# A change to a kernel

A Trainium2 kernel in raw Bass. Each change is traced through the code before it is run; then its result is given, and at the end why.

## The inputs

From the reference program:

~~~python
kernel_name = 'mk_early_fusion_d1_tok_img256_r4_47b9ef'
~~~

The reference program's inputs, by name, type and shape:

~~~text
x: float32 [2, 64, 64, 64]
txt: float32 [2, 77, 64]
L0_tok_conv1_w: float32 [16, 64]
L0_tok_conv1_b: float32 [16]
L0_tok_bn_gamma: float32 [16]
L0_tok_bn_beta: float32 [16]
L0_tok_bn_mean: float32 [16]
L0_tok_bn_var: float32 [16]
L0_tok_conv2_w: float32 [9, 16]
L0_tok_conv2_b: float32 [9]
L0_attn_kw1: float32 [64, 64]
L0_attn_kb1: float32 [64]
L0_attn_kw2: float32 [32, 64]
L0_attn_kb2: float32 [32]
L0_attn_qw1: float32 [64, 64]
L0_attn_qb1: float32 [64]
L0_attn_qw2: float32 [32, 64]
L0_attn_qb2: float32 [32]
L0_attn_vw: float32 [64, 64]
L0_attn_vb: float32 [64]
L0_ffn_hl_w: float32 [4, 16, 64]
L0_ffn_hl_b: float32 [4, 16]
L0_ffn_wq: float32 [4, 4, 16, 16]
L0_ffn_wk: float32 [4, 16, 16]
L0_ffn_wv: float32 [4, 16, 16]
L0_ffn_gate_w: float32 [4, 4, 64]
L0_ffn_gate_b: float32 [4, 4]
L0_ffn_ln_g: float32 [16]
L0_ffn_ln_b: float32 [16]
L0_ffn_fc1_w: float32 [16, 16]
L0_ffn_fc1_b: float32 [16]
L0_ffn_fc2_w: float32 [16, 16]
L0_ffn_fc2_b: float32 [16]
L0_ffn_fnorm_g: float32 [16]
L0_ffn_fnorm_b: float32 [16]
L0_ffn_fgate_w: float32 [4, 64]
~~~

## The kernel

This version passes the check below. Parts that the changes do not touch are left out, as marked.

~~~python
import numpy as np
import concourse.bass as bass
from concourse import mybir
from contextlib import ExitStack
BATCH, CH, ROWS, COLS, TEXT = 2, 64, 64, 64, 77
FEAT = 64
IMAGE = CH * ROWS
TOKENS = IMAGE + TEXT
P = 128
TILES = -(-TOKENS // P)
PADDED = TILES * P
TAPS = 9
REDUCED = 16
PHASES = 32
NH, NE, HD = 4, 4, 16
HEADS = BATCH * NH
TURNS = HEADS
BN_EPS, LN_EPS, FFN_EPS = 1e-5, 1e-5, 1e-8
BANK = 512
CHUNKS = [(c, min(BANK, PADDED - c)) for c in range(0, PADDED, BANK)]
# ... lines 21 to 27 stand in the diff
    ("fc2_b", P), ("fn_g", HD), ("fn_b", HD), ("fgate", 8),
    ("ident", P), ("keep", P), ("neg_s", P), ("neg_t", P), ("inv_norm", TILES), ("phase", 3),
]
AT, _n = {}, 0
for _name, _w in WIDTHS:
    AT[_name] = (_n, _n + _w)
    _n += _w
PACKED = _n
def build(nc, x, txt, packed, out):
    fp32, bf16 = mybir.dt.float32, mybir.dt.bfloat16
    ALU, ACT, AX = mybir.AluOpType, mybir.ActivationFunctionType, mybir.AxisListType
    top = ExitStack()
    def sem(name):
        return top.enter_context(nc.semaphore(name))
    tokens_dram = nc.dram_tensor("tokens_scratch", [BATCH, IMAGE, FEAT], fp32, kind="Internal").ap()
    keys_dram = nc.dram_tensor("keys_scratch", [3, P + HD, PADDED], bf16, kind="Internal").ap()
    queries_dram = nc.dram_tensor("queries_scratch", [3, P + HD, NE, PADDED], bf16, kind="Internal").ap()
    with top:
        def sb(stack, name, shape, dt=fp32):
            return stack.enter_context(nc.sbuf_tensor(name, shape, dt))
        def pb(stack, name, shape, dt=fp32):
            return stack.enter_context(nc.psum_tensor(name, shape, dt))
        con = sb(top, "con", [P, PACKED])
        hid = sb(top, "hid", [P, TILES, BATCH * FEAT])
        def const(name, p0=0, p1=P, c0=0, c1=None):
            a, b = AT[name]
            return con[p0:p1, a + c0:(b if c1 is None else a + c1)]
        class Chain:
            def __init__(self, name):
                self.sem, self.n = sem(name), 0
            def __call__(self, eng, ins):
                self.n += 1
                ins.then_inc(self.sem, 1)
                eng.wait_ge(self.sem, self.n)
        def normalise_vector(dve, chain, data, cent, work, stat, groups, width, eps, squares, centred, varred, rooted):
            def wide(s):
                return s.unsqueeze(2).to_broadcast([P, groups, width])
            chain(dve, nc.vector.tensor_reduce(stat[:, 0, 0:groups], data, AX.X, ALU.add))
            chain(dve, nc.vector.tensor_scalar(stat[:, 0, 0:groups], stat[:, 0, 0:groups], 1.0 / width, None, ALU.mult))
            chain(dve, nc.vector.tensor_tensor(cent, data, wide(stat[:, 0, 0:groups]), ALU.subtract))
            nc.vector.tensor_scalar(stat[:, 3, 0:1], stat[:, 0, 0:1], 0.0, None, ALU.mult).then_inc(centred, 1)
            dve.wait_ge(squares, 1)
            chain(dve, nc.vector.tensor_reduce(stat[:, 1, 0:groups], work, AX.X, ALU.add))
            nc.vector.tensor_scalar(stat[:, 1, 0:groups], stat[:, 1, 0:groups], 1.0 / width, eps, ALU.mult, ALU.add)\
                .then_inc(varred, 1)
            dve.wait_ge(rooted, 1)
            chain(dve, nc.vector.reciprocal(stat[:, 2, 0:groups], stat[:, 2, 0:groups]))
            chain(dve, nc.vector.tensor_tensor(cent, cent, wide(stat[:, 2, 0:groups]), ALU.mult))
        def normalise_scalar(act, cent, work, stat, groups, squares, centred, varred, rooted):
            act.wait_ge(centred, 1)
            nc.scalar.activation(work, cent, ACT.Square).then_inc(squares, 1)
            act.wait_ge(varred, 1)
            nc.scalar.activation(stat[:, 2, 0:groups], stat[:, 1, 0:groups], ACT.Sqrt).then_inc(rooted, 1)
# ... lines 81 to 112 stand in the diff
                                     tokens_dram[b].rearrange("(i p) f -> p i f", p=P)).then_inc(hid_in, 16)
# ... lines 114 to 185 stand in the diff
            stat = sb(st, "stat", [P, 4, GROUPS])
            cent = sb(st, "cent", [P, TILES, HALF])
            work = sb(st, "work", [P, TILES, HALF])
            normT = sb(st, "normT", [P, PADDED])
            hkq = sb(st, "hkq", [P, 2, 2, BANK])
            feat = [sb(st, f"feat{k}", [P, PADDED]) for k in range(2)]
            fold_abs = [cent[:, :, :].rearrange("p i f -> p (i f)"), work[:, :, :].rearrange("p i f -> p (i f)")]
            ps = [pb(st, f"ps2_{k}", [P, BANK]) for k in range(8)]
            names = ("squares", "centred", "varred", "rooted")
            ln1 = [sem("ln1_" + n) for n in names]
            ln1_done, tr_mm, tr_done = sem("ln1_done"), sem("tr_mm"), sem("tr_done")
            l1_mm, l1_done, l2_mm, l2_done, abs_done, feat_done = (
                sem(n) for n in ("l1_mm", "l1_done", "l2_mm", "l2_done", "abs_done", "feat_done"))
            own = Chain("phase_vector")
            with nc.Block() as block:
                v3 = lambda a: a[:, :, :].rearrange("p i (b f) -> p (i b) f", b=BATCH)
                @block.vector
                def _(dve):
                    normalise_vector(dve, own, v3(hid), v3(cent), v3(work), stat, GROUPS, FEAT, LN_EPS, *ln1)
                    nc.vector.tensor_scalar(stat[:, 3, 0:1], stat[:, 0, 0:1], 0.0, None, ALU.mult).then_inc(ln1_done, 1)
                    for k in range(2):
                        dve.wait_ge(l2_done, 2 * len(CHUNKS))
                        nc.vector.scalar_tensor_tensor(fold_abs[k], feat[k][:, :], const("phase", 0, P, 0, 1), feat[k][:, :],
                                                       ALU.mult, ALU.max).then_inc(abs_done, 1)
                @block.tensor
                def _(pe):
                    pe.wait_ge(ln1_done, 1)
                    for c, (c0, w) in enumerate(CHUNKS):
                        if c >= 2:
                            pe.wait_ge(tr_done, c - 1)
                        for t in range(w // P):
                            last = nc.tensor.transpose(ps[c % 2][:, t * P:(t + 1) * P], cent[:, c0 // P + t, :], const("ident"))
                        last.then_inc(tr_mm, 1)
                    for c in range(len(CHUNKS) + 1):
                        if c < len(CHUNKS):
                            c0, w = CHUNKS[c]
                            pe.wait_ge(tr_done, c + 1)
                            for k, name in enumerate(("kw1", "qw1")):
# ... lines 224 to 228 left out
                        if c >= 1:
                            c0, w = CHUNKS[c - 1]
                            for k, name in enumerate(("kw2", "qw2")):
# ... lines 232 to 238 left out
                def _(act):
                    normalise_scalar(act, v3(cent), v3(work), stat, GROUPS, *ln1)
                    for c, (c0, w) in enumerate(CHUNKS):
                        act.wait_ge(tr_mm, c + 1)
                        nc.scalar.activation(normT[:, c0:c0 + w], ps[c % 2][:, 0:w], ACT.Copy).then_inc(tr_done, 1)
                    for c in range(len(CHUNKS) + 1):
                        if c < len(CHUNKS):
                            c0, w = CHUNKS[c]
                            for k, name in enumerate(("kb1", "qb1")):
# ... lines 248 to 260 left out
                    for k in range(2):
                        act.wait_ge(abs_done, k + 1)
                        nc.scalar.activation(feat[k][:, :], fold_abs[k], ACT.Sin, bias=const("phase", 0, P, 2, 3),
                                             scale=const("phase", 0, P, 1, 2)).then_inc(feat_done, 1)
# ... lines 265 to 268 left out
            v_mm, v_sb, kt_mm, kt_sb, a_mm, a_sb, m_mm, m_sb, o_mm, o_sb, st_zero = (
                sem(n) for n in ("v_mm", "v_sb", "kt_mm", "kt_sb", "a_mm", "a_sb", "m_mm", "m_sb", "o_mm", "o_sb", "st_zero"))
            ps_v, ps_kt, ps_a, ps_m, ps_o = ps[0], ps[1], (ps[2], ps[3]), (ps[4], ps[7]), (ps[5], ps[6])
            with nc.Block() as block:
                @block.tensor
                def _(pe):
                    for i in range(TILES + 1):
# ... lines 276 to 287 left out
                        if i >= 1:
# ... lines 289 to 292 left out
                            else:
                                pe.wait_ge(m_sb, BATCH * j)
# ... lines 295 to 300 left out
                            for b in range(BATCH):
                                f = slice(b * FEAT, (b + 1) * FEAT)
                                last = nc.tensor.matmul(o[:, f], att[:, j % 2, b, :], val[:, j % 2, f], start=False, stop=(b == 1))
                            last.then_inc(o_mm, 1)
# ... lines 305 to 309 left out
                def _(act):
                    for i in range(TILES):
# ... lines 312 to 314 left out
                        nc.scalar.activation(keyT[:, i % 2, :], ps_kt[:, 0:P], ACT.Copy).then_inc(kt_sb, 1)
                @block.vector
                def _(dve):
                    for k in range(2):
                        nc.vector.memset(state[:, k, :], 0.0).then_inc(st_zero, 1)
                    for i in range(TILES + 1):
                        if i < TILES:
# ... lines 322 to 325 left out
                            nc.vector.tensor_tensor(val[:, i % 2, :], ps_v[:, 0:HALF], const("vb"), ALU.add).then_inc(v_sb, 1)
# ... lines 327 to 330 left out
                        if i >= 1:
                            j = i - 1
                            dve.wait_ge(o_mm, j + 1)
                            nc.vector.scalar_tensor_tensor(hid[:, j, :], ps_o[j % 2][:, 0:HALF], const("inv_norm", 0, P, j, j + 1),
                                                           hid[:, j, :], ALU.mult, ALU.add).then_inc(o_sb, 1)
                            if j < TILES - 1:
                                dve.wait_ge(m_mm, j + 1)
                                dve.wait_ge(m_sb, BATCH * j) if j else dve.wait_ge(st_zero, 2)
# ... lines 339 to 345 left out
        with ExitStack() as st:
# ... lines 347 to 352 left out
            rest = sb(st, "rest", [P, 3, BANK])
            ps = [pb(st, f"ps3_{k}", [P, BANK]) for k in range(8)]
            ln2 = [sem("ln2_" + n) for n in names]
            (ln2_done, tr2_mm, tr2_done, sx_mm, sx_done, sxt_mm, sxt_done, val_mm, val_done, val_zero, val_one,
             proj_mm, part1, rest1, part2, part3, part_out) = (sem(n) for n in (
# ... lines 358 to 363 left out
            with nc.Block() as block:
                @block.vector
                def _(dve):
                    normalise_vector(dve, own, v3(hid), v3(cent), v3(work), stat, GROUPS, FEAT, LN_EPS, *ln2)
                    nc.vector.tensor_scalar(stat[:, 3, 0:1], stat[:, 0, 0:1], 0.0, None, ALU.mult).then_inc(ln2_done, 1)
                    dve.wait_ge(val_one, HEADS)
                    for c, (c0, w) in enumerate(CHUNKS):
# ... lines 371 to 375 left out
                        for t in range(nt):
                            last = nc.vector.tensor_copy(
                                vals[:, :, c0 // P + t, 0:HD],
                                ps[2 + c % 2][:, t * P:(t + 1) * P].rearrange("p (h f) -> p h f", f=HD))
                        last.then_inc(val_done, 1)
                    for m in range(MATS):
                        for c, (c0, w) in enumerate(CHUNKS):
# ... lines 383 to 386 left out
                            nc.vector.scalar_tensor_tensor(rest[:, n % 3, 0:w], ps[4 + n % 4][:, 0:w], 1.0 if m == 0 else float(HD) ** 0.5,
                                                           part[:, m % 2, 0, c0:c0 + w], ALU.mult, ALU.subtract).then_inc(rest1, 1)
                @block.tensor
                def _(pe):
                    pe.wait_ge(ln2_done, 1)
                    for c, (c0, w) in enumerate(CHUNKS):
                        if c >= 2:
                            pe.wait_ge(tr2_done, c - 1)
                        for t in range(w // P):
                            last = nc.tensor.transpose(ps[c % 2][:, t * P:(t + 1) * P], cent[:, c0 // P + t, :], const("ident"))
                        last.then_inc(tr2_mm, 1)
# ... lines 398 to 403 left out
                    for c, (c0, w) in enumerate(CHUNKS):
# ... lines 405 to 407 left out
                        for t in range(w // P):
                            last = nc.tensor.transpose(ps[c % 2][:, t * P:(t + 1) * P], sxT[:, c0 + t * P:c0 + (t + 1) * P], const("ident"))
                        last.then_inc(sxt_mm, 1)
                        for t in range(w // P):
                            last = nc.tensor.matmul(ps[2 + c % 2][:, t * P:(t + 1) * P], sxT[:, c0 + t * P:c0 + (t + 1) * P], const("wv"),
                                                    start=True, stop=True)
                        last.then_inc(val_mm, 1)
# ... lines 415 to 422 left out
                def _(act):
                    normalise_scalar(act, v3(cent), v3(work), stat, GROUPS, *ln2)
                    act.wait_ge(ln2_done, 1)
                    for c, (c0, w) in enumerate(CHUNKS):
                        act.wait_ge(tr2_mm, c + 1)
                        nc.scalar.activation(normT[:, c0:c0 + w], ps[c % 2][:, 0:w], ACT.Copy).then_inc(tr2_done, 1)
                    act.wait_ge(tr2_mm, NC)
                    for c, (c0, w) in enumerate(CHUNKS):
                        act.wait_ge(sx_mm, c + 1)
                        nc.scalar.activation(sxT[:, c0:c0 + w], ps[2 + c % 2][:, 0:w], ACT.Identity, bias=const("hl_b")).then_inc(sx_done, 1)
                    for m in range(MATS):
                        if m >= 2:
                            act.wait_ge(part_out, 32 * (m - 1))
                        for c in range(NC + 1):
                            if c < NC:
# ... lines 438 to 440 left out
                                nc.scalar.activation(part[:, m % 2, 0, c0:c0 + w], ps[4 + n % 4][:, 0:w], ACT.Copy,
                                                     scale=1.0 if m == 0 else float(HD) ** 0.5).then_inc(part1, 1)
                            if c >= 1:
# ... lines 444 to 446 left out
                                nc.scalar.activation(part[:, m % 2, 1, c0:c0 + w], rest[:, n % 3, 0:w], ACT.Copy).then_inc(part2, 1)
                @block.gpsimd
                def _(pool):
# ... lines 450 to 453 left out
                    for m in range(MATS):
                        if m >= 2:
                            pool.wait_ge(part_out, 32 * (m - 1))
                        for c, (c0, w) in enumerate(CHUNKS):
                            n = m * NC + c
                            pool.wait_ge(part2, n + 1)
                            nc.gpsimd.tensor_tensor(part[:, m % 2, 2, c0:c0 + w], rest[:, n % 3, 0:w], part[:, m % 2, 1, c0:c0 + w],
                                                    ALU.subtract).then_inc(part3, 1)
                @block.sync
                def _(sp):
                    for m in range(MATS):
                        sp.wait_ge(part3, (m + 1) * NC)
                        dst = keys_dram if m == 0 else queries_dram[:, :, m - 1, :]
                        sp.dma_start(dst[:, 0:P, :].rearrange("a p t -> p a t"), part[:, m % 2, :, :]).then_inc(part_out, 16)
                        sp.dma_start(dst[:, P:P + HD, :].rearrange("a p t -> p a t"), part[0:HD, m % 2, :, :]).then_inc(part_out, 16)
                        sp.wait_ge(part_out, 32 * (m + 1))
        attn = sb(mid, "attn", [P, TILES, HEADS, NE * HD])
        K6 = 6 * HD
        KM = K6 + 3 * NE
# ... lines 473 to 476 left out
        with ExitStack() as st:
# ... lines 478 to 502 left out
            prep, head_go, head_done, heads_clear = sem("prep"), sem("head_go"), sem("head_done"), sem("heads_clear")
            k_in = [sem(f"k_in{k}") for k in range(3)]
            q_in = [sem(f"q_in{k}") for k in range(QSLOTS + 1)]
            turns, n_in = sem("turns"), sem("n_in")
            (v_in, qk_mm, exp_done, av_mm, av_read, fold_mm, divided, max_mm, max_read, row_max, split_a, split_b, split_c, max_split,
             bias_mm, bias_in, rec_done, sum_done) = loop_sems = [sem(n) for n in (
# ... lines 509 to 526 left out
            class Plan:
                def __init__(self, rows, with_weights):
# ... lines 529 to 544 left out
                    def bias(k):
# ... lines 546 to 590 left out
            with nc.Block() as block:
# ... lines 592 to 710 left out
                def _(dve):
                    def follow(plan, h):
                        for step in plan.steps:
# ... lines 714 to 745 left out
                            elif kind == "scale":
                                dve.wait_ge(rec_done, i + 1)
                                nc.vector.tensor_tensor(
                                    attn[:, i, bass.ds(h, 1), :].rearrange("p a (e f) -> p (a e) f", e=NE), fsum[:, :, 0:HD],
                                    rden[:, :].unsqueeze(2).to_broadcast([P, NE, HD]), ALU.mult).then_inc(divided, 1)
# ... lines 751 to 760 left out
                def _(pe):
                    def follow(plan, h):
                        if plan.weights:
                            pe.wait_ge(k_in[0], 48 * h + 48)
                        for step in plan.steps:
# ... lines 766 to 778 left out
                            if kind == "max":
# ... lines 780 to 790 left out
                                for a, (e, key0, w) in enumerate(max_items(i)[0][j]):
                                    for c in range(0, w, BANK):
# ... lines 793 to 795 left out
                                        last = nc.tensor.matmul(o, queries_of(i)[0:K6, e], source[0:K6, key0 + c:key0 + c + cw],
                                                                start=True, stop=not diag)
                                        if diag:
                                            last = nc.tensor.matmul(o[:, cw - P:cw], identb[:, :], negs[:, :], start=False, stop=True)
                                last.then_inc(max_mm, 1)
                            elif kind == "bias":
                                n = plan.order[(i, is_next)]
                                pe.wait_ge(max_split, n + 1)
                                for e in range(NE):
                                    last = nc.tensor.matmul(bank[K6:K6 + 32, e * P:(e + 1) * P], mpart[:, n % 2, e * 32:(e + 1) * 32],
                                                            identb[:, :], start=True, stop=True)
                                last.then_inc(bias_mm, 1)
                            elif kind == "score":
# ... lines 809 to 812 left out
                                last = nc.tensor.matmul(o, keys[0:KM, j * P:(j + 1) * P], queries_of(i)[0:KM], start=True, stop=(j < i))
                                if j == i:
                                    last = nc.tensor.matmul(o, identb[:, :], negt[:, :, :], start=False, stop=True)
                                last.then_inc(qk_mm, 1)
                            elif kind == "av":
# ... lines 818 to 822 left out
                                for jj in range(j, hi + 1):
                                    q = jj % 4
                                    last = nc.tensor.matmul(bank[32 * q:32 * q + 32, :], vhead[:, jj * 32:(jj + 1) * 32],
                                                            prob[:, nblock[(i, jj)] % NP, :], start=(jj < 4), stop=(jj + 4 > i))
                                last.then_inc(av_mm, 1)
                            elif kind == "fold":
                                pe.wait_ge(av_read, i + 1)
                                k = min(P, 32 * (i + 1))
                                for e in range(NE):
                                    last = nc.tensor.transpose(bank[:, e * P:e * P + k], osum[0:k, i % 2, e * P:(e + 1) * P],
                                                               const("ident", 0, k, 0, k))
                                last.then_inc(fold_mm, 1)
# ... lines 835 to 844 left out
        with ExitStack() as st:
# ... lines 846 to 858 left out
            (g_masked, gt_mm, gt_sb, gl_mm, g_sub, g_exp, fn_done, ft_mm, ft_sb, f1_mm, f1_relu, f1_done, f2_mm, fout_done, fo_mm, fo_sb,
             fg_mm, fg_sub, fg_exp, final, stored) = (sem(n) for n in (
                "g_masked", "gt_mm", "gt_sb", "gl_mm", "g_sub", "g_exp", "fn_done", "ft_mm", "ft_sb", "f1_mm", "f1_relu", "f1_done", "f2_mm",
                "fout_done", "fo_mm", "fo_sb", "fg_mm", "fg_sub", "fg_exp", "final", "stored"))
            f2_read = sem("f2_read")
            ln3 = [sem("ln3_" + n) for n in names]
            ln4 = [sem("ln4_" + n) for n in names]
# ... lines 866 to 872 left out
            with nc.Block() as block:
                @block.vector
                def _(dve):
# ... lines 876 to 889 left out
                    nc.vector.tensor_tensor(gate4, gate4, gsum[:, 0, :].unsqueeze(2).to_broadcast([P, G, NE]), ALU.subtract).then_inc(g_sub, 1)
# ... lines 891 to 908 left out
                    nc.vector.tensor_tensor(g16(mix), cent, broad(const("ln_b")), ALU.add).then_inc(fn_done, 1)
                    for c, (c0, w) in enumerate(CHUNKS):
                        dve.wait_ge(f1_relu, c + 1)
                        nc.vector.scalar_tensor_tensor(hT[:, c0:c0 + w], fT[:, c0:c0 + w], 0.0, hT[:, c0:c0 + w],
                                                       ALU.not_equal, ALU.mult).then_inc(f1_done, 1)
                    c3 = cent.rearrange("p (i g) d -> p i (g d)", i=TILES)
                    for c, (c0, w) in enumerate(CHUNKS):
# ... lines 916 to 918 left out
                        nc.vector.tensor_tensor(cc, ps[c % 2][:, 0:w].rearrange("p (i f) -> p i f", f=P),
                                                const("fc2_b").unsqueeze(1).to_broadcast([P, nt, P]), ALU.add).then_inc(f2_read, 1)
# ... lines 921 to 925 left out
                    nc.vector.tensor_tensor(g16(mix), cent, broad(const("fn_b")), ALU.add).then_inc(fout_done, 1)
# ... lines 927 to 937 left out
                    nc.vector.tensor_tensor(flat(mix), flat(mix), flat(hid), ALU.add).then_inc(final, 1)
                @block.tensor
                def _(pe):
                    pe.wait_ge(g_masked, 1)
                    for i in range(TILES + 1):
                        if i < TILES:
                            if i >= 2:
                                pe.wait_ge(gt_sb, i - 1)
                            for p in range(NE):
                                last = nc.tensor.transpose(ps[i % 2][:, p * P:(p + 1) * P], attn[:, i, 2 * p:2 * p + 2, :].rearrange("p h f -> p (h f)"), const("ident"))
                            last.then_inc(gt_mm, 1)
                        if i >= 1:
                            j = i - 1
                            pe.wait_ge(gt_sb, j + 1)
                            for p in range(NE):
                                c = 32 * (j % 16) + 8 * p
                                last = nc.tensor.matmul(ps[2 + j // 16][:, c:c + 8], gT[:, j % 2, p * P:(p + 1) * P],
                                                        const("gate", 0, P, 8 * (p % 2), 8 * (p % 2) + 8), start=True, stop=True)
                            last.then_inc(gl_mm, 1)
                    pe.wait_ge(fn_done, 1)
                    for c, (c0, w) in enumerate(CHUNKS):
                        if c >= 2:
                            pe.wait_ge(ft_sb, c - 1)
                        for t in range(w // P):
                            last = nc.tensor.transpose(ps[c % 2][:, t * P:(t + 1) * P], mix[:, c0 // P + t, :], const("ident"))
                        last.then_inc(ft_mm, 1)
# ... lines 964 to 968 left out
                    for c, (c0, w) in enumerate(CHUNKS):
# ... lines 970 to 972 left out
                        for t in range(w // P):
                            last = nc.tensor.matmul(ps[c % 2][:, t * P:(t + 1) * P], hT[:, c0 + t * P:c0 + (t + 1) * P], const("fc2"),
                                                    start=True, stop=True)
                        last.then_inc(f2_mm, 1)
                    pe.wait_ge(fout_done, 1)
                    for c, (c0, w) in enumerate(CHUNKS):
                        if c >= 2:
                            pe.wait_ge(fo_sb, c - 1)
                        for t in range(w // P):
                            last = nc.tensor.transpose(ps[c % 2][:, t * P:(t + 1) * P], mix[:, c0 // P + t, :], const("ident"))
                        last.then_inc(fo_mm, 1)
# ... lines 984 to 988 left out
                def _(act):
                    for i in range(TILES):
# ... lines 991 to 993 left out
                        nc.scalar.activation(gT[:, i % 2, :], ps[i % 2][:, :], ACT.Copy).then_inc(gt_sb, 1)
# ... lines 995 to 997 left out
                    for c, (c0, w) in enumerate(CHUNKS):
                        act.wait_ge(ft_mm, c + 1)
                        nc.scalar.activation(fT[:, c0:c0 + w], ps[c % 2][:, 0:w], ACT.Copy).then_inc(ft_sb, 1)
                    for c, (c0, w) in enumerate(CHUNKS):
                        act.wait_ge(f1_mm, c + 1)
                        nc.scalar.activation(hT[:, c0:c0 + w], ps[2 + c % 2][:, 0:w], ACT.Relu, bias=const("fc1_b")).then_inc(f1_relu, 1)
                    normalise_scalar(act, cent, work, stat, G, *ln4)
                    for c, (c0, w) in enumerate(CHUNKS):
                        act.wait_ge(fo_mm, c + 1)
                        nc.scalar.activation(fT[:, c0:c0 + w], ps[c % 2][:, 0:w], ACT.Copy).then_inc(fo_sb, 1)
                    act.wait_ge(fg_sub, 1)
                    nc.scalar.activation(gsum[:, 0, :], gsum[:, 0, :], ACT.Exp).then_inc(fg_exp, 1)
                @block.sync
                def _(sp):
                    sp.wait_ge(final, 1)
                    for b in range(BATCH):
                        f = slice(b * FEAT, (b + 1) * FEAT)
                        sp.dma_start(out[b, 0:IMAGE, :].rearrange("(i p) f -> p i f", p=P), mix[:, 0:TILES - 1, f]).then_inc(stored, 16)
                        sp.dma_start(out[b, IMAGE:TOKENS, :], mix[0:TEXT, TILES - 1, f]).then_inc(stored, 16)
                    sp.wait_ge(stored, 16 * 2 * BATCH)
def pack_constants(w):
    c = np.zeros((P, PACKED), np.float32)
    def put(name, array, p0=0, c0=0):
        a = AT[name][0] + c0
        c[p0:p0 + array.shape[0], a:a + array.shape[1]] = array
    def diagonal(name, block, copies, c0=0):
        for k in range(copies):
            put(name, block, k * block.shape[0], c0 + k * block.shape[1])
    def row(name, vector):
# ... lines 1027 to 1039 stand in the diff
        column(s + "b1", w[f"L0_attn_{s}b1"], BATCH)
        diagonal(s + "w2", np.concatenate([w[f"L0_attn_{s}w2"].T] * 2, axis=1), BATCH)
        column(s + "b2", w[f"L0_attn_{s}b2"], 2 * BATCH)
    diagonal("vw", w["L0_attn_vw"].T, BATCH)
    row("vb", np.tile(w["L0_attn_vb"], BATCH))
    hl = w["L0_ffn_hl_w"].reshape(NH * HD, FEAT)
    diagonal("hl", hl.T, BATCH)
    column("hl_b", w["L0_ffn_hl_b"].reshape(-1), BATCH)
    for b in range(BATCH):
        for n in range(NH):
            r = (b * NH + n) * HD
            put("wk", w["L0_ffn_wk"][n].T, r, r)
            put("wv", w["L0_ffn_wv"][n].T, r, r)
            for e in range(NE):
                put("wq", w["L0_ffn_wq"][n, e].T, r, e * P + r)
    for n in range(NH):
        put("gate", w["L0_ffn_gate_w"][n].T, n % 2 * FEAT, n // 2 * 8 + n % 2 * NE)
    row("gate_b", np.tile(w["L0_ffn_gate_b"].reshape(-1), BATCH))
    row("ln_g", w["L0_ffn_ln_g"])
    row("ln_b", w["L0_ffn_ln_b"])
    diagonal("fc1", w["L0_ffn_fc1_w"].T, HEADS)
    column("fc1_b", w["L0_ffn_fc1_b"], HEADS)
    diagonal("fc2", w["L0_ffn_fc2_w"].T, HEADS)
    row("fc2_b", np.tile(w["L0_ffn_fc2_b"], HEADS))
    row("fn_g", w["L0_ffn_fnorm_g"])
    row("fn_b", w["L0_ffn_fnorm_b"])
    diagonal("fgate", w["L0_ffn_fgate_w"].T, BATCH)
    a = np.arange(P)
    put("ident", np.eye(P, dtype=np.float32))
    put("keep", (a[:, None] <= a[None, :]).astype(np.float32))
    put("neg_s", np.where(a[None, :] > a[:, None], NEG, 0.0).astype(np.float32))
    put("neg_t", np.where(a[:, None] > a[None, :], NEG, 0.0).astype(np.float32))
    pos = (a[:, None] + P * np.arange(TILES)[None, :] + 1).astype(np.float64)
    put("inv_norm", (1.0 / np.sqrt(pos * PHASES)).astype(np.float32))
    cosine = (a // PHASES % 2 == 1)
    put("phase", np.stack([np.where(cosine, -1.0, 1.0), np.where(cosine, -PI_BELOW, PI_BELOW),
                           np.where(cosine, np.pi / 2, 0.0)], axis=1).astype(np.float32))
    return c
def kernel(**inputs):
    import concourse.bacc as _bacc
    from concourse.bass_utils import run_bass_kernel_spmd as _run
    inputs = {k: np.ascontiguousarray(v) for k, v in inputs.items()}
# ... lines 1082 to 1084 left out
    out = nc.dram_tensor("out_dram", (BATCH, TOKENS, FEAT), mybir.dt.float32, kind="ExternalOutput").ap()
# ... lines 1086 to 1088 left out
~~~

## The check

Each version is built for the chip and then run in the instruction-level simulator with its race detector on. The run must end, and the outputs must be finite and agree with the reference within bounds. A version can fail by a data race, a semaphore race, a deadlock, NaN or inf, wrong values, a read of memory that it has not written, or a refusal by the build. The simulator fills memory that was never written with NaN and refuses most reads of bytes that still belong to an earlier tile.

## Change 1, to the kernel above

~~~diff
--- before.py
+++ after.py
@@ -21,7 +21,7 @@
 NEG = -3.0e38
 PI_BELOW = 3.1415925
 WIDTHS = [
-    ("conv1", 32), ("conv2", TAPS * P), ("bn", 5), ("conv2_b", TAPS),
+    ("conv1", P), ("conv2", TAPS * P), ("bn", 5), ("conv2_b", TAPS),
     ("kw1", P), ("qw1", P), ("kb1", 1), ("qb1", 1), ("kw2", P), ("qw2", P), ("kb2", 1), ("qb2", 1),
     ("vw", P), ("vb", P), ("hl", P), ("hl_b", 1), ("wk", P), ("wq", NE * P), ("wv", P),
     ("gate", 16), ("gate_b", 32), ("ln_g", HD), ("ln_b", HD), ("fc1", P), ("fc1_b", 1), ("fc2", P),
@@ -81,32 +81,48 @@
         with ExitStack() as st:
             x_sb = sb(st, "x_sb", [P, ROWS * COLS])
             xpad = sb(st, "xpad", [P, ROWS + 2, COLS + 2])
-            red = sb(st, "red", [BATCH * REDUCED, ROWS * COLS])
+            red = sb(st, "red", [P, 2, BANK])
+            rrest = sb(st, "rrest", [P, 2, BANK])
+            rmid = sb(st, "rmid", [P, 2, BANK], bf16)
+            rpart = sb(st, "rpart", [P, ROWS * COLS], bf16)
+            wrest = sb(st, "wrest", [P, TAPS * P])
+            wmid = sb(st, "wmid", [P, TAPS * P], bf16)
+            wpart = [sb(st, f"wpart{k}", [P, TAPS * P], bf16) for k in range(2)]
             acc = sb(st, "acc", [P, ROWS * COLS])
-            prod = sb(st, "prod", [P, 4, BANK])
-            bn = sb(st, "bn", [BATCH * REDUCED, 4])
+            SLOTS = 8
+            prod = sb(st, "prod", [P, SLOTS, BANK])
+            bn = sb(st, "bn", [P, 4])
             ps_red = [pb(st, f"ps_red{k}", [P, BANK]) for k in range(2)]
             ps_tap = [pb(st, f"ps_tap{k}", [P, BANK]) for k in range(4)]
-            con_in, x_in, pad_zero, xpad_done = sem("con_in"), sem("x_in"), sem("pad_zero"), sem("xpad_done")
+            con_in, pad_zero, xpad_done, pair_sum = sem("con_in"), sem("pad_zero"), sem("xpad_done"), sem("pair_sum")
+            x_in = [sem(f"x_in{k}") for k in range(2)]
             bn_var, bn_root, bn_done = sem("bn_var"), sem("bn_root"), sem("bn_done")
-            red_mm, red_done, tap_mm, tap_prod, tap_added = (sem(n) for n in ("red_mm", "red_done", "tap_mm", "tap_prod", "tap_added"))
+            w_one, w_rest, w_mid, w_done = (sem(n) for n in ("w_one", "w_rest", "w_mid", "w_done"))
+            red_mm, red_done, red_one, red_rest, red_mid, red_low, red_parts, tap_mm, tap_prod, tap_added = (sem(n) for n in (
+                "red_mm", "red_done", "red_one", "red_rest", "red_mid", "red_low", "red_parts", "tap_mm", "tap_prod", "tap_added"))
             tok_out, hid_in, hid_zero = sem("tok_out"), sem("hid_in"), sem("hid_zero")
             own = Chain("tok_vector")
             NPX = ROWS * COLS // BANK
             R = BANK // COLS
-            QR = BATCH * REDUCED
+            Q = [slice(32 * k, 32 * k + 32) for k in range(4)]
+            TERMS = [(0, 2), (3,), (5,), (6,), (8,)]
+            term_of = [0, 0, 0, 1, 1, 2, 3, 3, 4]
+            px = lambda q: slice(q * BANK, (q + 1) * BANK)
             with nc.Block() as block:
                 @block.sync
                 def _(sp):
-                    sp.dma_start(x_sb[:, :], x.rearrange("b c h w -> (b c) (h w)")).then_inc(x_in, 16)
-                    sp.dma_start(con[:, :], packed).then_inc(con_in, 16)
+                    for half in range(2):
+                        f = slice(half * NPX // 2 * BANK, (half + 1) * NPX // 2 * BANK)
+                        sp.dma_start(x_sb[:, f], x.rearrange("b c h w -> (b c) (h w)")[:, f]).then_inc(x_in[half], 16)
+                        if half == 0:
+                            sp.dma_start(con[:, :], packed).then_inc(con_in, 16)
                     sp.wait_ge(hid_zero, 1)
                     sp.dma_start(hid[0:TEXT, TILES - 1, :].rearrange("p (b f) -> p b f", b=BATCH),
                                  txt.rearrange("b t f -> t b f")).then_inc(hid_in, 16)
                     tok_v = tokens_dram.rearrange("b (c h) w -> (b c) (h w)", c=CH)
                     for q in range(NPX):
-                        sp.wait_ge(tap_added, q * TAPS + TAPS)
-                        sp.dma_start(tok_v[:, q * BANK:(q + 1) * BANK], acc[:, q * BANK:(q + 1) * BANK]).then_inc(tok_out, 16)
+                        sp.wait_ge(tap_added, (q + 1) * len(TERMS))
+                        sp.dma_start(tok_v[:, px(q)], acc[:, px(q)]).then_inc(tok_out, 16)
                     sp.wait_ge(tok_out, 16 * NPX)
                     for b in range(BATCH):
                         sp.dma_start(hid[:, 0:TILES - 1, b * FEAT:(b + 1) * FEAT],
@@ -114,72 +130,124 @@
                     sp.wait_ge(hid_in, 16 * (1 + BATCH))
                 @block.tensor
                 def _(pe):
-                    pe.wait_ge(x_in, 16)
                     pe.wait_ge(con_in, 16)
                     for q in range(NPX):
+                        pe.wait_ge(x_in[2 * q // NPX], 16)
                         if q >= 2:
                             pe.wait_ge(red_done, q - 1)
-                        nc.tensor.matmul(ps_red[q % 2][0:QR, :], const("conv1"), x_sb[:, q * BANK:(q + 1) * BANK],
-                                         start=True, stop=True).then_inc(red_mm, 1)
+                        nc.tensor.matmul(ps_red[q % 2][:, :], const("conv1"), x_sb[:, px(q)], start=True, stop=True).then_inc(red_mm, 1)
+                    pe.wait_ge(w_done, 5)
                     for q in range(NPX):
-                        pe.wait_ge(red_done, q + 1)
+                        pe.wait_ge(red_parts, q + 1)
+                        pe.wait_ge(red_low, q + 1)
                         for k in range(TAPS):
                             n = q * TAPS + k
                             if n >= 4:
                                 pe.wait_ge(tap_prod, n - 3)
-                            nc.tensor.matmul(ps_tap[n % 4][:, :], const("conv2", 0, QR, k * P, (k + 1) * P),
-                                             red[:, q * BANK:(q + 1) * BANK], start=True, stop=True).then_inc(tap_mm, 1)
+                            for half in range(2):
+                                last = nc.tensor.matmul(ps_tap[n % 4][:, :], wpart[half][:, k * P:(k + 1) * P], rpart[:, px(q)],
+                                                        start=(half == 0), stop=(half == 1))
+                            last.then_inc(tap_mm, 1)
                 @block.scalar
                 def _(act):
-                    act.wait_ge(x_in, 16)
-                    act.wait_ge(pad_zero, 1)
-                    nc.scalar.activation(xpad[:, 1:ROWS + 1, 1:COLS + 1],
-                                         x_sb[:, :].rearrange("p (h w) -> p h w", h=ROWS), ACT.Copy).then_inc(xpad_done, 1)
+                    act.wait_ge(con_in, 16)
+                    nc.scalar.activation(wpart[0][:, :], const("conv2"), ACT.Copy).then_inc(w_one, 1)
+                    act.wait_ge(w_rest, 1)
+                    nc.scalar.activation(wmid[:, :], wrest[:, :], ACT.Copy).then_inc(w_mid, 1)
+                    act.wait_ge(w_mid, 1)
+                    nc.scalar.activation(wpart[0][Q[3], :], wmid[Q[3], :], ACT.Copy).then_inc(w_done, 1)
                     act.wait_ge(bn_var, 1)
                     nc.scalar.activation(bn[:, 1:2], bn[:, 0:1], ACT.Sqrt).then_inc(bn_root, 1)
                     act.wait_ge(bn_done, 1)
-                    for q in range(NPX):
-                        act.wait_ge(red_mm, q + 1)
-                        nc.scalar.activation(red[:, q * BANK:(q + 1) * BANK], ps_red[q % 2][0:QR, :], ACT.Relu,
-                                             bias=bn[:, 3:4], scale=bn[:, 2:3]).then_inc(red_done, 1)
+                    for q in range(NPX + 1):
+                        if q < NPX:
+                            act.wait_ge(red_mm, q + 1)
+                            if q >= 2:
+                                act.wait_ge(red_rest, q - 1)
+                            nc.scalar.activation(red[:, q % 2, :], ps_red[q % 2][:, :], ACT.Relu,
+                                                 bias=bn[:, 3:4], scale=bn[:, 2:3]).then_inc(red_done, 1)
+                            act.wait_ge(red_done, q + 1)
+                            nc.scalar.activation(rpart[:, px(q)], red[:, q % 2, :], ACT.Copy).then_inc(red_one, 1)
+                        if q >= 1:
+                            p = q - 1
+                            act.wait_ge(red_rest, p + 1)
+                            if p >= 2:
+                                act.wait_ge(red_low, p - 1)
+                            nc.scalar.activation(rmid[:, p % 2, :], rrest[:, p % 2, :], ACT.Copy).then_inc(red_mid, 1)
+                            act.wait_ge(red_mid, p + 1)
+                            nc.scalar.activation(rpart[Q[1], px(p)], rmid[Q[1], p % 2, :], ACT.Copy).then_inc(red_parts, 1)
+                        if q == 1:
+                            act.wait_ge(pad_zero, 1)
+                            act.wait_ge(x_in[1], 16)
+                            nc.scalar.activation(xpad[:, 1:ROWS + 1, 1:COLS + 1],
+                                                 x_sb[:, :].rearrange("p (h w) -> p h w", h=ROWS), ACT.Copy).then_inc(xpad_done, 1)
                 @block.vector
                 def _(dve):
-                    nc.vector.memset(xpad[:, :, :], 0.0).then_inc(pad_zero, 1)
                     dve.wait_ge(con_in, 16)
-                    b1, gamma, beta, mean, var = (const("bn", 0, QR, k, k + 1) for k in range(5))
+                    b1, gamma, beta, mean, var = (const("bn", 0, P, k, k + 1) for k in range(5))
                     nc.vector.tensor_scalar(bn[:, 0:1], var, BN_EPS, None, ALU.add).then_inc(bn_var, 1)
+                    dve.wait_ge(w_one, 1)
+                    nc.vector.tensor_tensor(wrest[:, :], const("conv2"), wpart[0][:, :], ALU.subtract).then_inc(w_rest, 1)
+                    dve.wait_ge(w_mid, 1)
+                    nc.vector.tensor_tensor(wpart[1][Q[0], :], wrest[Q[0], :], wmid[Q[0], :], ALU.subtract).then_inc(w_done, 1)
+                    for k in (1, 2):
+                        nc.vector.tensor_copy(wpart[1][Q[k], :], wmid[Q[k], :]).then_inc(w_done, 1)
+                    nc.vector.memset(wpart[1][Q[3], :], 0.0).then_inc(w_done, 1)
                     dve.wait_ge(bn_root, 1)
                     own(dve, nc.vector.reciprocal(bn[:, 2:3], bn[:, 1:2]))
                     own(dve, nc.vector.tensor_tensor(bn[:, 2:3], bn[:, 2:3], gamma, ALU.mult))
                     own(dve, nc.vector.tensor_tensor(bn[:, 3:4], b1, mean, ALU.subtract))
                     own(dve, nc.vector.tensor_tensor(bn[:, 3:4], bn[:, 3:4], bn[:, 2:3], ALU.mult))
                     nc.vector.tensor_tensor(bn[:, 3:4], bn[:, 3:4], beta, ALU.add).then_inc(bn_done, 1)
+                    def rest(q):
+                        dve.wait_ge(red_one, q + 1)
+                        if q >= 2:
+                            dve.wait_ge(red_mid, q - 1)
+                        nc.vector.tensor_tensor(rrest[:, q % 2, :], red[:, q % 2, :], rpart[:, px(q)], ALU.subtract).then_inc(red_rest, 1)
+                    def low(q):
+                        dve.wait_ge(red_mid, q + 1)
+                        nc.vector.tensor_tensor(rpart[Q[2], px(q)], rrest[Q[2], q % 2, :], rmid[Q[2], q % 2, :], ALU.subtract)\
+                            .then_inc(red_low, 1)
+                    rest(0)
+                    low(0)
                     dve.wait_ge(xpad_done, 1)
                     for q in range(NPX):
                         for k in range(TAPS):
                             n = q * TAPS + k
+                            if k == 1 and q + 1 < NPX:
+                                rest(q + 1)
+                            if k == 5 and q + 1 < NPX:
+                                low(q + 1)
                             dve.wait_ge(tap_mm, n + 1)
-                            if n >= 4:
-                                dve.wait_ge(tap_added, n - 3)
+                            if n >= SLOTS:
+                                m = n - SLOTS
+                                dve.wait_ge(tap_added, m // TAPS * len(TERMS) + term_of[m % TAPS] + 1)
                             di, dj = k // 3, k % 3
-                            nc.vector.scalar_tensor_tensor(
-                                prod[:, n % 4, :].rearrange("p (r w) -> p r w", w=COLS),
+                            ins = nc.vector.scalar_tensor_tensor(
+                                prod[:, n % SLOTS, :].rearrange("p (r w) -> p r w", w=COLS),
                                 ps_tap[n % 4][:, :].rearrange("p (r w) -> p r w", w=COLS), const("conv2_b", 0, P, k, k + 1),
-                                xpad[:, q * R + di:q * R + di + R, dj:dj + COLS], ALU.add, ALU.mult).then_inc(tap_prod, 1)
+                                xpad[:, q * R + di:q * R + di + R, dj:dj + COLS], ALU.add, ALU.mult)
+                            ins.then_inc(tap_prod, 1)
+                            if k % 3 == 1:
+                                dve.wait_ge(tap_prod, n + 1)
+                                nc.vector.tensor_tensor(prod[:, (n - 1) % SLOTS, :], prod[:, (n - 1) % SLOTS, :],
+                                                        prod[:, n % SLOTS, :], ALU.add).then_inc(pair_sum, 1)
                 @block.gpsimd
                 def _(pool):
                     nc.gpsimd.memset(hid[:, TILES - 1, :], 0.0).then_inc(hid_zero, 1)
+                    nc.gpsimd.memset(xpad[:, :, :], 0.0).then_inc(pad_zero, 1)
                     for q in range(NPX):
-                        a = acc[:, q * BANK:(q + 1) * BANK]
-                        for k in range(TAPS):
+                        a = acc[:, px(q)]
+                        for t, taps in enumerate(TERMS):
+                            k = taps[-1]
                             n = q * TAPS + k
                             pool.wait_ge(tap_prod, n + 1)
-                            if k == 0:
-                                ins = nc.gpsimd.tensor_copy(a, prod[:, n % 4, :])
-                            else:
-                                pool.wait_ge(tap_added, n)
-                                ins = nc.gpsimd.tensor_tensor(a, a, prod[:, n % 4, :], ALU.add)
-                            ins.then_inc(tap_added, 1)
+                            if t in (0, 1, 3):
+                                pool.wait_ge(pair_sum, 3 * q + (0, 1, None, 2)[t] + 1)
+                            other = prod[:, (q * TAPS + taps[0]) % SLOTS, :] if t == 0 else a
+                            if q + t > 0:
+                                pool.wait_ge(tap_added, q * len(TERMS) + t)
+                            nc.gpsimd.tensor_tensor(a, other, prod[:, n % SLOTS, :], ALU.add).then_inc(tap_added, 1)
         HALF = BATCH * FEAT
         GROUPS = TILES * BATCH
         with ExitStack() as st:
@@ -1027,13 +1095,14 @@
         put(name, np.broadcast_to(vector[None, :], (P, vector.shape[0])))
     def column(name, vector, copies):
         put(name, np.tile(vector, copies)[:, None])
-    diagonal("conv1", w["L0_tok_conv1_w"].T, BATCH)
-    for k in range(TAPS):
-        for b in range(BATCH):
-            tap = np.broadcast_to(w["L0_tok_conv2_w"][k][:, None], (REDUCED, CH))
-            put("conv2", tap, b * REDUCED, k * P + b * CH)
+    for copy in range(4):
+        diagonal("conv1", w["L0_tok_conv1_w"].T, BATCH, copy * BATCH * REDUCED)
+        for k in range(TAPS):
+            for b in range(BATCH):
+                tap = np.broadcast_to(w["L0_tok_conv2_w"][k][:, None], (REDUCED, CH))
+                put("conv2", tap, (copy * BATCH + b) * REDUCED, k * P + b * CH)
     for k, name in enumerate(("conv1_b", "bn_gamma", "bn_beta", "bn_mean", "bn_var")):
-        put("bn", np.tile(w["L0_tok_" + name], BATCH)[:, None], 0, k)
+        put("bn", np.tile(w["L0_tok_" + name], 4 * BATCH)[:, None], 0, k)
     row("conv2_b", w["L0_tok_conv2_b"])
     for s in "kq":
         diagonal(s + "w1", w[f"L0_attn_{s}w1"].T, BATCH)
~~~

### Trace

1. The diff, hunk by hunk.
 - WIDTHS: `conv1` grows from 32 to P columns, so PACKED grows by 96 columns.
 - SBUF: `red` becomes two slots. `rrest`, `rmid`, `rpart`, `wrest`, `wmid` and `wpart` are new. `prod` goes to 8 slots and `bn` to P rows.
 - Semaphores: `x_in` splits in two; `pair_sum`, `w_*` and five more `red_*` appear.
 - sync: x arrives in two halves, and the output wait counts `len(TERMS)` = 5 per block.
 - tensor: the reduction output takes all 128 partitions, and each tap becomes two bf16 matmuls gated by `red_parts`, `red_low` and `w_done`.
 - scalar: weight split, then a pipelined Relu and split per block, with the xpad copy at q == 1.
 - vector: weight rests, `rest(q)`, `low(q)`, taps and pair sums.
 - gpsimd: xpad memset, and five additions per block.
 - pack_constants: four copies of conv1, conv2 and bn.

2. Space. PACKED is 4016 columns, 16064 bytes; `hid` is 33*128*4 = 16896. The stack holds x_sb 16384, xpad 17424, red 4096, rrest 4096, rmid 2048, rpart 8192, wrest 4608, wmid 2304, wpart 4608, acc 16384, prod 16384 and bn 16, which is 96544. The sum is 129504 bytes per partition, far below about 208 KiB. Later stages grow only by 384 bytes.

3. Constants and arithmetic. `diagonal("conv1", ..., copy * BATCH * REDUCED)` places each copy at column 32*copy, so the four copies fill columns 0 to 127. conv2 rows at (copy*BATCH + b)*16 fill 128 rows. Hence `red` holds the same 32 rows in each quadrant. With r = r1+r2+r3 and w likewise, wpart[0] is w1,w1,w1,w2 and rpart is r1,r2,r3,r1. wpart[1] is w3,w2,w2,0. The sum is w1r1+w1r2+w1r3+w2r1+w3r1+w2r2+w2r3, so the quadrants carry the intended split.

4. Weight preparation. ACT writes wpart[0], `w_one` = 1. DVE subtracts, `w_rest` = 1. ACT writes wmid, `w_mid` = 1, waits for it itself, then rewrites wpart[0][Q[3]], after DVE's read. DVE then issues one subtraction, two copies and a memset. With ACT's increment that is 5 in total, and `pe.wait_ge(w_done, 5)` needs every one of them, so no subset can satisfy it. Both SBUF inputs of each subtraction start in the same quadrant. These matmuls are bf16 with bf16 on both sides.

5. x halves. The xpad copy reads both halves but waits only `x_in[1]`. Is half 0 covered? ACT has already waited `red_mm` ≥ 1, and PE issued that matmul after `x_in[0]` ≥ 16. It is covered. PE's index 2*q//8 gives 0 for q = 0..3 and 1 for q = 4..7, matching halves of 2048 columns.

6. The PE program order with NPX = 4096/512 = 8. The first loop runs `for q in range(NPX):` with `pe.wait_ge(red_done, q - 1)` for q ≥ 2. Only after all eight matmuls come `pe.wait_ge(w_done, 5)` and the first tap, hence the first `tap_mm`. The loop's last trip, q = 7, needs `red_done` ≥ 6. Trip q = 4 needs 3 and trip q = 5 needs 4.

7. The ACT program, by hand.
 - q = 0: `red_mm` ≥ 1, Relu, `red_done` = 1, `red_one` = 1.
 - q = 1: Relu, `red_done` = 2, `red_one` = 2. Then p = 0: `red_rest` ≥ 1, rmid, `red_mid` = 1, `red_parts` = 1. Then the xpad copy, `xpad_done` = 1.
 - q = 2: `act.wait_ge(red_rest, q - 1)` is `red_rest` ≥ 1, met. Relu, `red_done` = 3, `red_one` = 3. Then p = 1: `act.wait_ge(red_rest, p + 1)` asks for `red_rest` ≥ 2.

8. Who gives the second `red_rest`? DVE runs `rest(0)` and `low(0)` before `dve.wait_ge(xpad_done, 1)`. `rest(1)` stands in the tap loop under `if k == 1 and q + 1 < NPX`, at q = 0. Trip k = 0 comes first and executes `dve.wait_ge(tap_mm, n + 1)`, that is `tap_mm` ≥ 1. So `rest(1)` cannot issue before one tap matmul has completed.

9. Does the first tap come without it? PE has to leave its first loop. With `red_done` at 3, q = 4 passes and gives `red_mm` = 5. At q = 5 it waits for `red_done` ≥ 4. The fourth Relu is ACT's q = 3 trip, after the p = 1 part of trip q = 2. That part waits for `red_rest` ≥ 2, which waits for `tap_mm` ≥ 1, which stands behind PE's q = 5 wait. The cycle is PE on ACT, ACT on DVE, DVE on PE. Each engine's waits run in its own program order, so no other instruction supplies a missing increment: `red_done` is raised only by the Relu, `red_rest` only by `rest`, `tap_mm` only by the taps.

10. Other slot uses, briefly. `red` slots are freed by `red_rest`, `rrest` by `red_mid`, `rmid` by `red_low`. In `prod`, the pair sum waits for its own second product through `tap_prod`, and gpsimd waits on `pair_sum` for terms 0, 1 and 3. These lie mostly past the stall. The accesses before it (weights, blocks 0 to 2, xpad memset through `pad_zero`) are ordered by the waits above.

11. Weighing. Nothing printed points to a refusal by the build, and no unordered access is found before the stall. The cycle of step 9 depends on no timing: every schedule arrives at `red_done` = 3, `red_rest` = 1, `tap_mm` = 0. The forecast is a deadlock in the first block of the kernel.

Verdict before the run: it deadlocks (chance of passing: 3 in 100).

### Result

The version deadlocked.

~~~text
DeadlockException: Deadlock detected!
simulate(): machine quiescent with 23 timeline(s) still parked — deadlock:
  core 0 I-363: parked on SemWait { wait: SyncWait { sync_type: semaphore, id: 116, ant_name: Some("red_rest"), wait_mode: sem_ge_imm, wait_value: Some(2), wait_reg: None }, receive_overhead_ns: 8 }
  core 0 I-448: parked on SemWait { wait: SyncWait { sync_type: semaphore, id: 120, ant_name: Some("tap_mm"), wait_mode: sem_ge_imm, wait_value: Some(1), wait_reg: None }, receive_overhead_ns: 7 }
[cut]
~~~

## Trying a fix

Step 9 found this cycle: the parked `red_rest` 2 is ACT's split of block 1, the parked `tap_mm` 1 is DVE's first tap, and the message is cut before PE's `red_done` 4. Taps must start before all reductions finish, so PE's order is changed.

~~~diff
--- before.py
+++ after.py
@@ -132,19 +132,23 @@
                 def _(pe):
                     pe.wait_ge(con_in, 16)
-                    for q in range(NPX):
-                        pe.wait_ge(x_in[2 * q // NPX], 16)
-                        if q >= 2:
-                            pe.wait_ge(red_done, q - 1)
-                        nc.tensor.matmul(ps_red[q % 2][:, :], const("conv1"), x_sb[:, px(q)], start=True, stop=True).then_inc(red_mm, 1)
-                    pe.wait_ge(w_done, 5)
-                    for q in range(NPX):
-                        pe.wait_ge(red_parts, q + 1)
-                        pe.wait_ge(red_low, q + 1)
+                    for q in range(NPX + 2):
+                        if q < NPX:
+                            pe.wait_ge(x_in[2 * q // NPX], 16)
+                            if q >= 2:
+                                pe.wait_ge(red_done, q - 1)
+                            nc.tensor.matmul(ps_red[q % 2][:, :], const("conv1"), x_sb[:, px(q)], start=True, stop=True).then_inc(red_mm, 1)
+                        if q < 2:
+                            continue
+                        if q == 2:
+                            pe.wait_ge(w_done, 5)
+                        p = q - 2
+                        pe.wait_ge(red_parts, p + 1)
+                        pe.wait_ge(red_low, p + 1)
                         for k in range(TAPS):
-                            n = q * TAPS + k
+                            n = p * TAPS + k
                             if n >= 4:
                                 pe.wait_ge(tap_prod, n - 3)
                             for half in range(2):
-                                last = nc.tensor.matmul(ps_tap[n % 4][:, :], wpart[half][:, k * P:(k + 1) * P], rpart[:, px(q)],
+                                last = nc.tensor.matmul(ps_tap[n % 4][:, :], wpart[half][:, k * P:(k + 1) * P], rpart[:, px(p)],
                                                         start=(half == 0), stop=(half == 1))
                             last.then_inc(tap_mm, 1)
~~~

Before the taps of block p, PE has issued reductions through p + 2. DVE can then run `rest(p + 1)` at k = 1, and `low(p + 1)` at k = 5 finds `red_mid` p + 2, because ACT's next Relu has its `red_mm`. All counts and the SBUF total stay. The later slot reuses and the pair sums, now reached for the first time, remain the main risk; recounting them shows each reader covered, so a pass is expected. Chance of passing: 88 in 100.

The patched version passed the check.

The pass confirms that the new order runs to the end with outputs in bounds; the patched version was not run on a chip. It cures the fault and keeps the whole change, giving up only that all reductions precede the taps. "Taps must start before all reductions finish" is too strong: `rpart` holds all eight blocks, so DVE could instead run every `rest` and `low` before its tap loop.

## Why change 1 failed

The deciding rule comes from the code: each engine's waits block what follows in its program, and no other instruction raises these semaphores. Before the change `red` held all eight blocks, and ACT's Relus waited for nothing that DVE's tap loop supplied, so PE could finish every reduction first. The Trainium skill's page on debugging hangs lists unsatisfiable semaphore waits as a cause, so a chip would hang too (not run).

The trace in hindsight. Steps 6 to 9 decided it, and they hold. Recounted, the stall values are `red_done` 3, `red_rest` 1, `tap_mm` 0. The result settles that the build accepted the kernel, since the simulator ran. The arithmetic of step 3 and the slot reuse of step 10 lie mostly past the stall in the failing version (the third Relu's reuse of a `red` slot comes before it); the patched version keeps those lines and passes the check. No deciding step rested on left-out lines.

To carry over. When a producer loop on one engine comes whole before its consumer loop and its outputs pass through slots, count how far it can run before a slot is freed only by work that the consumer loop starts. Do this whenever a change puts a refill, such as `rest(q + 1)`, inside the consumer's loop.
